# A change to a kernel

A Trainium2 kernel in raw Bass. Each change is traced through the code before it is run; then its result is given, and at the end why.

## The inputs

From the reference program:

~~~python
kernel_name = 'mk_sandwich_d2_jaxref_r8_0dda1b'
~~~

The reference program's inputs, by name, type and shape:

~~~text
L0_attn_x: float32 [2, 2048, 128]
L0_attn_Wq: float32 [128, 128]
L0_attn_Wk: float32 [128, 128]
L0_attn_Wv: float32 [128, 128]
L0_attn_Wo: float32 [128, 128]
L0_attn_lq1: float32 [8]
L0_attn_lk1: float32 [8]
L0_attn_lq2: float32 [8]
L0_attn_lk2: float32 [8]
L0_attn_ln_g: float32 [16]
L0_attn_ln_b: float32 [16]
L0_ffn_w_up: float32 [512, 128]
L0_ffn_w_down: float32 [128, 512]
L1_attn_ln_weight: float32 [128]
L1_attn_ln_bias: float32 [128]
L1_attn_k_weight: float32 [512, 128]
L1_attn_q_weight: float32 [512, 128]
L1_attn_bias: float32 [128]
L1_ffn_gate_w: float32 [32, 128]
L1_ffn_gate_bias: float32 [32]
L1_ffn_expert_gate: float32 [32, 64, 128]
L1_ffn_expert_up: float32 [32, 64, 128]
L1_ffn_expert_down: float32 [32, 128, 64]
L1_ffn_shared_gate: float32 [128, 128]
L1_ffn_shared_up: float32 [128, 128]
L1_ffn_shared_down: float32 [128, 128]
~~~

## The kernel

This version passes the check below. Parts that the changes do not touch are left out, as marked.

~~~python
import concourse.bass as bass
from concourse import mybir
# ... lines 3 to 8 stand in the diff
AX = mybir.AxisListType
RMAX = bass.bass_isa.ReduceOp.max
RADD = bass.bass_isa.ReduceOp.add
P = 128
B = 2
N = 2048
NT = B * N // P
TB = NT // B
H = 8
S2 = 16
D = 8
DV = 16
# ... lines 21 to 26 left out
RING = 4
SAFE = 40.0
ONE = 1
LAM_INIT = 0.8 - 0.6 * 2.718281828459045 ** (-0.3 * 12)
class Chain:
    def __init__(self, eng, sem, base=0):
        self.eng, self.sem, self.base, self.n = eng, sem, base, 0
# ... lines 34 to 37 left out
class Semaphores:
# ... lines 39 to 48 left out
    def start(self, eng):
        for handle in self.from_one:
            eng.sem_inc(handle, ONE)
# ... lines 52 to 55 left out
            def _(pool):
                for handle in self.handles:
                    pool.sem_clear(handle)
# ... lines 59 to 131 left out
def attention_layer(nc, a, sb, pb, sem, xs, o_all, ident, identb, DEBUG=None):
    with ExitStack() as ctx:
# ... lines 134 to 141 left out
        st = sbt("st", [P, NT, 6], F32)
# ... lines 143 to 147 left out
        xnT = sbt("xnT", [P, 2, P], F32)
# ... lines 149 to 169 left out
        low = sbt("low", [P, RING - 1, 1024], BF16)
# ... lines 171 to 201 left out
        carried = sem("carried")
# ... lines 203 to 220 left out
        low_done = [sem(f"low_done{s}") for s in range(RING - 1)]
# ... lines 222 to 226 left out
        with nc.Block() as block:
            @block.sync
            def _(sp):
                for c in range(4):
                    sp.dma_start(xs[:, 8 * c:8 * c + 8, :], a["x"][:, 8 * c:8 * c + 8, :]).then_inc(loaded, 16)
                sp.dma_start(wqkv[:], a["wqkv"]).then_inc(loaded, 16)
                sp.dma_start(sel[:], a["sel"]).then_inc(loaded, 16)
                sp.dma_start(ident[:], a["ident"]).then_inc(loaded, 16)
                sp.dma_start(lqk[:], a["lqk"].partition_broadcast(P)).then_inc(loaded, 16)
            @block.gpsimd
            def _(pool):
                pool.memset(q_rows[:], 0.0).then_inc(preset, 1)
                pool.memset(k_rows[:], 0.0).then_inc(preset, 1)
                pool.memset(V[:], 0.0).then_inc(preset, 1)
                pool.memset(qts[:], 0.0).then_inc(preset, 1)
                pool.memset(vts32[:], 0.0).then_inc(preset, 1)
                pool.wait_ge(preset, 5)
                pool.memset(vts32[:, :, 3 * DV:3 * DV + 1], 1.0).then_inc(preset, 1)
                pool.memset(k_rows[:, :, :, SH:SH + 3], 1.0).then_inc(preset, 1)
                pool.memset(V[:, :, :, 3 * DV:3 * DV + 1], 1.0).then_inc(preset, 1)
                sem.start(pool)
            @block.scalar
            def _(act):
                act.wait_ge(lam_sum, 1)
                act.activation(lam4[:, 2:4], lam4[:, 0:2], ACT.Exp).then_inc(lam_exp, 1)
                act.wait_ge(mv_ready, 1)
                act.activation(rstd[:], var[:], ACT.Sqrt).then_inc(rstd_done, 1)
            @block.vector
            def _(dve):
# ... lines 256 to 260 left out
                dve.tensor_reduce(lam4[:, 0:2], lqk[:, 0::2, :], AX.X, ALU.add).then_inc(lam_sum, 1)
                for tile in tiles(dve):
                    dve.bn_stats(tile(st), tile(xs)).then_inc(dve_done, 1)
# ... lines 264 to 272 left out
                for tile in tiles(dve):
                    dve.tensor_scalar(tile(xn), tile(xs), tile(mean),
                                      tile(rstd), ALU.subtract, ALU.mult).then_inc(dve_done, 1)
                ch.n += NT
                dve.wait_ge(dve_done, ch.n)
        with nc.Fori(0, B) as b:
            with ExitStack() as pctx, nc.Block() as block:
# ... lines 280 to 292 left out
                def _(sp):
                    with sp.Fori(0, HB) as k:
                        for s in range(2):
                            sp.wait_ge(xT_ready[s], ONE + b * HB + k)
                            sp.dma_start(xslot[:, s, :], xn[:, bass.ds(b * TB + 2 * k + s, 1), :]
                                         .rearrange("p a d -> p (a d)")).then_inc(x_in[s], 16)
# ... lines 299 to 325 left out
                def _(act):
                    def front(t, s, used):
                        act.wait_ge(xT_ready[s], ONE + used + 1)
                        act.copy(xnT[:, s, :], ps_x[s][:, 0:P]).then_inc(xT_copied[s], 1)
# ... lines 330 to 333 left out
                        act.copy(qkv[:, s, P:3 * P], ps_qkv[s][:, P:3 * P]).then_inc(qkv_copied[s], 1)
# ... lines 335 to 339 left out
                    def back(t, s, used):
                        act.wait_ge(split_done[s], ONE + used + 1)
                        act.sem_inc(carried, 1)
# ... lines 343 to 351 left out
                def _(dve):
                    def front(t, s, used):
# ... lines 354 to 361 left out
                        dve.tensor_tensor(rest[:, s, :], qkv[:, s, :], hi, ALU.subtract).then_inc(build_chain, 1)
# ... lines 363 to 365 left out
                        dve.tensor_tensor(lo, rest[:, s, :], mid, ALU.subtract).then_inc(split_done[s], 1)
# ... lines 367 to 387 left out
                    dve.tensor_reduce(bound[:, 0:1], nall[:, 0:S2], AX.X, ALU.max).then_inc(bound_chain, 1)
# ... lines 389 to 399 left out
                def _(pool):
                    with pool.Fori(0, HB) as k:
                        for s in range(2):
# ... lines 403 to 406 left out
                            pool.sem_inc(carried, 1)
# ... lines 408 to 411 left out
                    pool.sem_inc(carried, 1)
                    pool.partition_all_reduce(nall[:], nmax[:], P, RMAX).then_inc(nall_ready, 1)
            with ExitStack() as pctx, nc.Block() as block:
# ... lines 415 to 418 left out
                def _(pe):
                    m = pe.value_load(state_i[0:1, 0:1], min_val=0, max_val=1)
                    with pe.If(pe.value_load(state_i[0:1, 1:2], min_val=0, max_val=1) > 0):
                        for i in range(2):
                            with pe.Fori(0, H) as h:
                                head = m * HEADS + i * H + h
                                pe.wait_ge(keys_masked, head + 1)
                                pe.sem_inc(carried, 1)
# ... lines 427 to 436 left out
                        pe.sem_inc(carried, 1)
# ... lines 438 to 442 left out
                def _(dve):
                    m = dve.value_load(state_i[0:1, 0:1], min_val=0, max_val=1)
                    with dve.If(dve.value_load(state_i[0:1, 1:2], min_val=0, max_val=1) > 0):
                        for i in range(2):
                            dve.memset(kts[:], 0.0).then_inc(shift_chain, 1)
                            dve.wait_ge(shift_chain, m * 6 + i + 1)
                            dve.sem_inc(carried, 1)
# ... lines 450 to 475 left out
                def _(act):
                    m = act.value_load(state_i[0:1, 0:1], min_val=0, max_val=1)
                    with act.If(act.value_load(state_i[0:1, 1:2], min_val=0, max_val=1) > 0):
                        act.wait_ge(shift_T, m + 1)
                        act.copy(low[0:3 * S2, 0:2, :].rearrange("p r n -> p (r n)"),
                                 ps_m[0][0:3 * S2, 0:N // 2].bitcast(BF16)).then_inc(shift_copied, 1)
                @block.sync
                def _(sp):
                    m = sp.value_load(state_i[0:1, 0:1], min_val=0, max_val=1)
                    with sp.If(sp.value_load(state_i[0:1, 1:2], min_val=0, max_val=1) > 0):
                        sp.wait_ge(shift_copied, m + 1)
                        for j in range(3):
                            for i in range(2):
                                row = j * S2 + i * H
                                sp.dma_start(QT[ROW * i + SH + j:ROW * i + SH + j + 1, :, :],
                                             low[row:row + H, 0:2, :]).then_inc(shift_rows, 16)
                        sp.wait_ge(shift_rows, (m + 1) * 6 * 16)
                        sp.sem_inc(carried, 1)
            with ExitStack() as pctx, nc.Block() as block:
# ... lines 495 to 502 left out
                def _(sp):
                    with sp.Fori(0, H) as h:
                        with sp.Fori(0, 2) as qp:
# ... lines 506 to 514 left out
                            for c in range(4):
# ... lines 516 to 523 left out
                                sp.dma_start(vts32[:, c, 0:DV],
                                             V32[:, RING * c + RING - 1, bass.ds(h * DV, DV)]).then_inc(v_in[c], 16)
                            load_q(1)
                @block.tensor
                def _(pe):
# ... lines 529 to 541 left out
                    def values(u, x):
# ... lines 543 to 559 left out
                        pe.wait_ge(low_done[slot], U * (G // RING) + x // RING + 1)
                        for i in range(2):
                            high = prob[:, slot, 512 * i:512 * (i + 1)].bitcast(BF16)[:, 1::2]
# ... lines 563 to 605 left out
                def _(act):
# ... lines 607 to 614 left out
                    def evacuate(u, r):
# ... lines 616 to 619 left out
                        act.copy(stack[:, 0:512], ps_o[:, 0, :]).then_inc(evac0, 1)
# ... lines 621 to 635 left out
                def _(dve):
                    def lows(u, x):
# ... lines 638 to 642 left out
                        dve.tensor_tensor(low[:, slot, :], prob[:, slot, :], prob[:, slot, :].bitcast(BF16)[:, 1::2],
                                          ALU.subtract).then_inc(low_done[slot], 1)
# ... lines 645 to 650 left out
                    def normalise(u, r):
# ... lines 652 to 655 left out
                        dve.reciprocal(rec[:], tot[:, :, DV]).then_inc(norm_chain, 1)
# ... lines 657 to 663 left out
                        dve.tensor_tensor(o_all[:, bass.ds(U * 8 + r * 4, 4), :], onrm[:, 0:4, :], ot[:],
                                          ALU.subtract).then_inc(norm_chain, 1)
# ... lines 666 to 679 left out
                        for x in range(7, G + 7):
                            step(u, x)
                    for x in range(7, G):
                        step(NU - 1, x)
                    evacuate(NU - 1, 1)
                    normalise(NU - 1, 1)
FF = 512
NK3 = 512
KF = FF // P
CH = 512
CT = CH // P
NC = B * N // CH
# ... lines 692 to 697 stand in the diff
    chain = sem(name + "_dve")
    var_ready = sem(name + "_var_ready")
    rstd_done = sem(name + "_rstd_done")
    shifted = sem(name + "_shifted")
    with nc.Block() as block:
        @block.vector
        def _(dve):
            ch = Chain(dve, chain)
            mean_rstd(dve, ch, st, mean, var, tmp)
            if factor is not None:
                ch(dve.tensor_tensor(var, var, factor, ALU.mult))
                ch(dve.tensor_tensor(var, var, factor, ALU.mult))
            dve.tensor_scalar(var, var, 1e-5, None, ALU.add).then_inc(var_ready, 1)
            dve.wait_ge(rstd_done, 1)
            ch(dve.reciprocal(rstd, rstd))
# ... lines 713 to 715 left out
            for g in range(NT // 8):
                dve.wait_ge(shifted, 8 * (g + 1))
                for t in range(8 * g, 8 * g + 8):
                    dve.scalar_tensor_tensor(xs[:, t, :], y[:, t, :], rstd[:, t:t + 1], xs[:, t, :],
                                             ALU.mult, ALU.add).then_inc(chain, 1)
                ch.n += 8
                if not last:
                    dve.wait_ge(chain, ch.n)
                    for t in range(8 * g, 8 * g + 8):
                        dve.bn_stats(st[:, t, :], xs[:, t, :]).then_inc(chain, 1)
                    ch.n += 8
            dve.wait_ge(chain, ch.n)
        @block.scalar
        def _(act):
            act.wait_ge(var_ready, 1)
            act.activation(rstd, var, ACT.Sqrt).then_inc(rstd_done, 1)
            act.wait_ge(var_ready, 2)
            for t in range(NT):
                act.activation(xs[:, t, :], xs[:, t, :], ACT.Identity, bias=tmp[:, t:t + 1], scale=1.0) \
                    .then_inc(shifted, 1)
def later_layers(nc, a, sem, xs, o_all, ident, identb, out):
    with ExitStack() as ctx:
# ... lines 738 to 740 left out
        st = sbt("stats", [P, NT, 6])
# ... lines 742 to 745 left out
        scale = sbt("scale2", [P, NT])[:]
        scalars = (mean, var, tmp, rstd)
        slot = sbt("slot", [P, 2, CT, P])
        xT = sbt("xT", [P, 2, CH])
# ... lines 750 to 752 left out
        wg = sbt("wg", [P, EALL * P])
        wu = sbt("wu", [P, EALL * P])
        wd = sbt("wd", [P, EALL, P])
# ... lines 756 to 761 left out
        carried = sem("carried_later")
# ... lines 763 to 772 left out
        with nc.Block() as block:
            @block.sync
            def _(sp):
                sp.dma_start(wo[:], a["wo"]).then_inc(w_in, 16)
                sp.dma_start(lng[:], a["lng"]).then_inc(w_in, 16)
                sp.dma_start(lnb[:], a["lnb"]).then_inc(w_in, 16)
                sp.dma_start(wg[:], a["wg"]).then_inc(moe_in, 16)
                sp.dma_start(wu[:], a["wu"]).then_inc(moe_in, 16)
                sp.dma_start(wd[:], a["wd"]).then_inc(moe_in, 16)
                sp.dma_start(gw[:], a["gw"]).then_inc(moe_in, 16)
                sp.dma_start(gbias[:], a["gb"].partition_broadcast(P)).then_inc(moe_in, 16)
                sp.dma_start(esel_f[:], a["esel"]).then_inc(esel_in, 16)
            @block.vector
            def _(dve):
                ch = Chain(dve, g_chain)
                ch(dve.tensor_reduce(gsum[:], o_all[:], AX.X, ALU.add))
                ch(dve.tensor_scalar(gsum[:], gsum[:], 1.0 / DV, None, ALU.mult))
                ch(dve.tensor_tensor(o_all[:], o_all[:], bc(gsum[:], n_g, DV), ALU.subtract))
                dve.wait_ge(g_sq, 1)
                ch(dve.tensor_reduce(gvar[:], gsq[:], AX.X, ALU.add))
                dve.tensor_scalar(gvar[:], gvar[:], 1.0 / DV, 1e-5, ALU.mult, ALU.add).then_inc(g_var, 1)
                dve.wait_ge(esel_in, 16)
                ch(dve.tensor_copy(esel[:], esel_f[:]))
                dve.wait_ge(g_rstd, 1)
                ch(dve.reciprocal(grstd[:], grstd[:]))
            @block.scalar
            def _(act):
                act.wait_ge(g_chain, 3)
                act.activation(gsq[:], o_all[:], ACT.Square).then_inc(g_sq, 1)
                act.wait_ge(g_var, 1)
                act.activation(grstd[:], gvar[:], ACT.Sqrt).then_inc(g_rstd, 1)
        group.close()
        def slots(name, from_one=False):
            return [sem(f"{name}{s}", ONE if from_one else 0) for s in range(2)]
        with ExitStack() as pctx, nc.Block() as block:
# ... lines 808 to 810 left out
            y_ready, y_copied, stat = slots("p1_y", True), slots("p1_yc", True), sem("p1_stat")
# ... lines 812 to 814 left out
            def _(sp):
                sem.start(sp)
            @block.vector
            def _(dve):
# ... lines 819 to 826 left out
                def back(c, s, used):
                    dve.wait_ge(y_copied[s], ONE + used + 1)
                    for t in range(CT):
                        dve.bn_stats(st[:, CT * c + t:CT * c + t + 1, :], y[:, CT * c + t:CT * c + t + 1, :]) \
                            .then_inc(stat, 1)
# ... lines 832 to 836 left out
                dve.wait_ge(stat, NT)
# ... lines 838 to 855 left out
            def _(act):
                act.wait_ge(w_in, 48)
                def front(c, s, used):
                    act.wait_ge(t_ready[s], ONE + used + 1)
                    act.wait_ge(y_ready[s], ONE + used)
                    act.activation(xT[:, s, :], ps_t[s][:], ACT.Identity, bias=lnb[:], scale=lng[:]) \
                        .then_inc(t_copied[s], 1)
                def back(c, s, used):
                    act.wait_ge(y_ready[s], ONE + used + 1)
                    act.sem_inc(carried, 1)
                    act.copy(y[:, bass.ds(CT * c, CT), :].rearrange("p t d -> p (t d)"), ps_y[s][:]) \
                        .then_inc(y_copied[s], 1)
                two_ahead(act, front, back, NC)
        add_normalised(nc, sem, "res1", xs, y, st, scalars)
        small = sem("l2_small")
        with ExitStack() as l2:
# ... lines 872 to 874 left out
            down = sb2("down", [P, KF, P])
# ... lines 876 to 884 left out
            loaded, chain, asum_ready, aall_ready, sqrt_in, sqrt_out = (sem("l2_" + n) for n in (
                "loaded", "chain", "asum", "aall", "sqrt_in", "sqrt_out"))
            with nc.Block() as block:
                @block.sync
                def _(sp):
                    sp.dma_start(up[:], a["up"]).then_inc(loaded, 16)
                    sp.dma_start(down[:], a["down"]).then_inc(loaded, 16)
                @block.gpsimd
                def _(pool):
                    pool.memset(ones[:], 1.0)
                    pool.wait_ge(asum_ready, 1)
                    pool.partition_all_reduce(aall[:], asum[:], P, RADD).then_inc(aall_ready, 1)
                @block.scalar
                def _(act):
                    act.wait_ge(sqrt_in, 1)
                    act.activation(rstd, scale, ACT.Sqrt).then_inc(sqrt_out, 1)
                    act.wait_ge(small, 1)
                    act.activation(scale, tmp, ACT.Sqrt).then_inc(small, 1)
                @block.vector
                def _(dve):
                    ch = Chain(dve, chain)
                    mean_rstd(dve, ch, st, mean, var, tmp)
                    dve.tensor_scalar(scale, var, 1e-5, None, ALU.add).then_inc(sqrt_in, 1)
# ... lines 908 to 928 left out
            with ExitStack() as pctx, nc.Block() as block:
# ... lines 930 to 934 left out
                t_ready, t_copied, h_done, sum_done, y_ready = (
                    slots("p2_" + n, True) for n in ("t", "tc", "hd", "sum", "y"))
                y_copied, stat, r_copied = sem("p2_yc", ONE), sem("p2_stat"), sem("p2_rc", ONE)
                @block.sync
                def _(sp):
                    sem.start(sp)
                @block.vector
                def _(dve):
# ... lines 943 to 955 left out
                    def statistics(c, s, used):
                        dve.wait_ge(y_copied, ONE + c + 1)
                        dve.tensor_copy(rms[:, bass.ds(CT * c, CT)], ps_r[:, 0:CT]).then_inc(r_copied, 1)
                        for t in range(CT):
                            dve.bn_stats(st[:, bass.ds(CT * c + t, 1), :], y[:, bass.ds(CT * c + t, 1), :]) \
                                .then_inc(stat, 1)
                    two_ahead(dve, front, back, NC, statistics)
                    dve.wait_ge(stat, NT)
                @block.tensor
                def _(pe):
                    def front(c, s, used):
# ... lines 967 to 972 left out
                        for k in range(KF):
                            pe.wait_ge(h_done[1 - s], ONE + (used + s) * KF)
                            pe.matmul(ps_h[:, k, :], up[:, k * P:(k + 1) * P], xT[:, s, :], start=True, stop=True) \
                                .then_inc(h_ready[s], 1)
                    def back(c, s, used):
                        pe.wait_ge(h_done[s], ONE + (used + 1) * KF)
# ... lines 979 to 991 left out
                def _(act):
                    def front(c, s, used):
                        act.wait_ge(t_ready[s], ONE + used + 1)
                        act.copy(xT[:, s, :], ps_t[:]).then_inc(t_copied[s], 1)
                        act.wait_ge(y_ready[s], ONE + used)
                        for k in range(KF):
                            act.wait_ge(h_ready[s], used * KF + k + 1)
                            act.activation(hid[:, s, k, :], ps_h[:, k, :], ACT.Gelu).then_inc(h_done[s], 1)
                        act.wait_ge(h_done[s], ONE + (used + 1) * KF)
                        act.wait_ge(sum_done[1 - s], ONE + used + s)
                        act.activation(hsq[:], hid[:, s, :, :], ACT.Square).then_inc(sq_done[s], 1)
                    def back(c, s, used):
                        act.wait_ge(y_ready[s], ONE + used + 1)
                        act.sem_inc(carried, 1)
# ... lines 1006 to 1011 left out
                def _(act):
                    act.wait_ge(q, 1)
                    act.activation(rms[:], rms[:], ACT.Sqrt).then_inc(q, 1)
                @block.vector
                def _(dve):
                    dve.tensor_scalar(rms[:], rms[:], 1.0 / FF, None, ALU.mult).then_inc(q, 1)
                    dve.wait_ge(q, 2)
                    ch = Chain(dve, q, 2)
                    ch(dve.tensor_scalar(rms[:], rms[:], 1e-8, None, ALU.add))
                    ch(dve.reciprocal(rms[:], rms[:]))
            add_normalised(nc, sem, "res2", xs, y, st, scalars, rms[:])
        third_layer(nc, a, sem, xs, y, o_all, st, scalars, scale, slot, xT, ident, slots, carried)
        add_normalised(nc, sem, "res3", xs, y, st, scalars)
        experts(nc, a, sem, xs, y, st, scalars, scale, slot, xT, ident, identb, slots,
                wg, wu, wd, gw, gbias, esel, moe_in, carried)
        add_normalised(nc, sem, "res4", xs, y, st, scalars, last=True)
# ... lines 1028 to 1030 left out
            def _(sp):
                for c in range(4):
                    sp.dma_start(out[:, 8 * c:8 * c + 8, :], xs[:, 8 * c:8 * c + 8, :]).then_inc(stored, 16)
                sp.wait_ge(stored, 64)
def third_layer(nc, a, sem, xs, y, o_all, st, scalars, scale, slot, xT, ident, slots, carried):
    mean, var, tmp, rstd = scalars
    with ExitStack() as l3:
# ... lines 1038 to 1049 left out
        loaded, kc, pc, kt_ready, zs, shift_ready, xn_ready, squares = (sem("l3_" + n) for n in (
# ... lines 1051 to 1053 left out
        with ExitStack() as pctx, nc.Block() as block:
            ps_k = pctx.enter_context(nc.psum_tensor("p3_k", [P, NK3], F32))
            @block.sync
            def _(sp):
                sp.dma_start(kw[:], a["kw"]).then_inc(loaded, 16)
                sp.dma_start(qw[:], a["qw"]).then_inc(loaded, 16)
                for dst, n in ((bias3, "bias3"), (w3, "w3"), (b3, "b3")):
                    sp.dma_start(dst[:], a[n].partition_broadcast(P)).then_inc(loaded, 16)
            @block.vector
            def _(dve):
# ... lines 1064 to 1067 left out
                dve.tensor_scalar(kn[:], kn[:], 1e-24, None, ALU.max).then_inc(pc, 1)
                dve.wait_ge(pc, 2)
# ... lines 1070 to 1073 left out
                dve.tensor_scalar(scale, var, 1e-5, None, ALU.add).then_inc(pc, 1)
                dve.wait_ge(pc, 4)
# ... lines 1076 to 1078 left out
                dve.tensor_scalar(tmp, tmp, 1e-12, None, ALU.add).then_inc(pc, 1)
                dve.wait_ge(pc, 6)
                ch(dve.reciprocal(tmp, tmp))
                ch(dve.tensor_tensor(scale, rstd, tmp, ALU.mult))
                dve.scalar_tensor_tensor(tmp, mean, -1.0, scale, ALU.mult, ALU.mult).then_inc(shift_ready, 1)
# ... lines 1084 to 1093 left out
                dve.tensor_scalar(zn[:], zn[:], 1e-24, None, ALU.max).then_inc(pc, 1)
                dve.wait_ge(pc, 8)
                ch(dve.reciprocal(zn[:], zn[:]))
            @block.scalar
            def _(act):
# ... lines 1099 to 1102 left out
                for i, (n, root) in enumerate(((kn[:], kn[:]), (scale, rstd), (tmp, tmp))):
                    act.wait_ge(pc, 2 * i + 1)
                    act.activation(root, n, ACT.Sqrt).then_inc(pc, 1)
                act.wait_ge(kt_ready, 1)
                act.copy(kT[:], ps_k[:]).then_inc(kt_ready, 1)
                act.wait_ge(shift_ready, 1)
                for t in range(NT):
                    act.activation(y[:, t, :], xs[:, t, :], ACT.Identity, bias=tmp[:, t:t + 1],
                                   scale=scale[:, t:t + 1]).then_inc(xn_ready, 1)
# ... lines 1112 to 1114 left out
                act.wait_ge(pc, 7)
                act.activation(zn[:], zn[:], ACT.Sqrt).then_inc(pc, 1)
            @block.tensor
            def _(pe):
                pe.wait_ge(kc, 4)
                for k in range(KF):
                    last = pe.transpose(ps_k[:, k * P:(k + 1) * P], kw[:, k, :], ident[:])
                last.then_inc(kt_ready, 1)
# ... lines 1123 to 1125 left out
        with ExitStack() as pctx, nc.Block() as block:
# ... lines 1127 to 1134 left out
            def _(sp):
                sem.start(sp)
            @block.vector
            def _(dve):
# ... lines 1139 to 1151 left out
                def third(c, s, used):
                    dve.wait_ge(ln_m_done[s], used + 1)
                    dve.tensor_tensor(d_all[:, bass.ds(c, 1), :].rearrange("p a n -> p (a n)"), ln_p[:, s, :],
                                      s_sb[:, s, :], ALU.subtract).then_inc(d_done[s], 1)
# ... lines 1156 to 1172 left out
            def _(act):
                def front(c, s, used):
                    act.wait_ge(t_ready[s], ONE + used + 1)
                    act.copy(xT[:, s, :], ps_t[:]).then_inc(t_copied[s], 1)
                def back(c, s, used):
# ... lines 1178 to 1180 left out
                    act.activation(ln_p[:, s, :], s_sb[:, s, :], ACT.Ln, bias=1.0, scale=1.0).then_inc(lns, 1)
# ... lines 1182 to 1186 left out
        with ExitStack() as pctx, nc.Block() as block:
# ... lines 1188 to 1191 left out
            stat = sem("p3c_stat")
# ... lines 1193 to 1195 left out
            def _(sp):
                sem.start(sp)
            @block.gpsimd
            def _(pool):
                pool.memset(half_b[:], 0.5).then_inc(hb, 1)
            @block.scalar
            def _(act):
                act.wait_ge(hb, 1)
                for c in range(NC):
                    act.activation(d_all[:, c, :], d_all[:, c, :], ACT.Tanh, scale=0.25).then_inc(ac, 1)
                act.wait_ge(ac, NC)
                def first(c, s, used):
# ... lines 1208 to 1211 left out
                    act.sem_inc(carried, 1)
# ... lines 1213 to 1218 left out
                def third(c, s, used):
                    act.wait_ge(x_ready[s], ONE + used + 1)
                    act.sem_inc(carried, 1)
# ... lines 1222 to 1225 left out
            def _(dve):
# ... lines 1227 to 1229 left out
                def second(c, s, used):
                    dve.wait_ge(w8_done[s], used + 1)
                    dve.wait_ge(x_ready[s], ONE + used)
                    dve.scalar_tensor_tensor(pw[:, s, :],
                                             d_all[:, bass.ds(c, 1), :].rearrange("p a n -> p (a n)"),
                                             0.7853981633974483,
                                             w_2[:, s, :], ALU.add, ALU.mult).then_inc(pw_done[s], 1)
                def third(c, s, used):
                    dve.wait_ge(x_copied[s], ONE + used + 1)
                    for t in range(CT):
                        dve.bn_stats(st[:, bass.ds(CT * c, CT), :][:, t:t + 1, :],
                                     y[:, bass.ds(CT * c, CT), :][:, t:t + 1, :]).then_inc(stat, 1)
                pipelined3(dve, first, second, third, NC)
                dve.wait_ge(stat, NT)
            @block.tensor
            def _(pe):
                with pe.Fori(0, NC // 2) as k:
                    for s in range(2):
                        pe.wait_ge(pw_done[s], ONE + k + 1)
                        pe.wait_ge(x_copied[s], ONE + k)
                        for t in range(CT):
                            for j in range(KF):
                                last = pe.matmul(ps_x[s][:, t * P:(t + 1) * P], pw[:, s, j * CH + t * P:j * CH + (t + 1) * P],
                                                 qw[:, j, :], start=(j == 0), stop=(j == KF - 1))
                        last.then_inc(x_ready[s], 1)
        xc, xp = sem("l3_xc"), sem("l3_xp")
        with nc.Block() as block:
            @block.scalar
            def _(act):
                act.wait_ge(xp, 1)
                act.activation(zn[:], zn[:], ACT.Sqrt).then_inc(xp, 1)
            @block.vector
            def _(dve):
                ch = Chain(dve, xc)
                mean_rstd(dve, ch, st, mean, var, tmp)
# ... lines 1265 to 1268 left out
                ch(dve.reciprocal(zn[:], zn[:]))
# ... lines 1270 to 1272 left out
                ch.n += NT
                dve.wait_ge(xc, ch.n)
                for t in range(NT):
                    dve.bn_stats(st[:, t, :], y[:, t, :]).then_inc(xc, 1)
                ch.n += NT
                dve.wait_ge(xc, ch.n)
def experts(nc, a, sem, xs, y, st, scalars, scale, slot, xT, ident, identb, slots,
            wg, wu, wd, gw, gbias, esel, moe_in, carried):
    mean, var, tmp, rstd = scalars
    NG, TOPK, BIG = 4, 8, 3.0e38
    EG = E // NG
# ... lines 1284 to 1290 stand in the diff
        eq = sb4("eq", [P, NT, E])
        m1 = sb4("m1", [P, NT * NG])
        m2 = sb4("m2", [P, NT * NG])
        cnt = sb4("cnt", [P, NT * NG])
        rank = sb4("rank", [P, NT, NG])
        cmp = sb4("cmp", [P, NT, NG])
        top8 = sb4("top8", [P, NT, TOPK])
        wsum = sb4("wsum", [P, NT])
# ... lines 1299 to 1319 stand in the diff
            ps_t = [pctx.enter_context(nc.psum_tensor(f"p4_t{s}", [P, CH], F32)) for s in range(2)]
# ... lines 1321 to 1327 stand in the diff
            @block.vector
            def _(dve):
                with dve.Fori(0, NC // 2) as k:
                    for s in range(2):
                        dve.wait_ge(t_ready[s], ONE + k)
                        for t in range(CT):
                            i = CT * (2 * k + s) + t
                            last = dve.tensor_scalar(slot[:, s, t, :], xs[:, bass.ds(i, 1), :].rearrange("p a d -> p (a d)"),
                                                     mean[:, bass.ds(i, 1)], rstd[:, bass.ds(i, 1)],
                                                     ALU.subtract, ALU.mult)
                        last.then_inc(xn_ready[s], 1)
            @block.tensor
            def _(pe):
                def front(c, s, used):
                    pe.wait_ge(xn_ready[s], used + 1)
                    pe.wait_ge(t_copied[s], ONE + used)
                    for t in range(CT):
                        last = pe.transpose(ps_t[s][:, t * P:(t + 1) * P], slot[:, s, t, :], ident[:])
                    last.then_inc(t_ready[s], 1)
                def back(c, s, used):
                    pe.wait_ge(t_copied[s], ONE + used + 1)
                    for t in range(CT):
                        last = pe.matmul(ps_l[s][:, t * E:(t + 1) * E], xT[:, s, t * P:(t + 1) * P], gw[:],
# ... lines 1351 to 1354 left out
            def _(act):
                def front(c, s, used):
                    act.wait_ge(t_ready[s], ONE + used + 1)
                    act.wait_ge(l_ready[s], ONE + used)
                    act.wait_ge(all_copied[s], ONE + used)
                    act.copy(xT[:, s, :], ps_t[s][:]).then_inc(t_copied[s], 1)
                def back(c, s, used):
                    act.wait_ge(l_ready[s], ONE + used + 1)
                    act.sem_inc(carried, 1)
                    act.activation(sc[:, bass.ds(CT * c, CT), :].rearrange("p t e -> p (t e)"),
                                   ps_l[s][:, 0:CT * E], ACT.Sigmoid).then_inc(sig_done, 1)
                two_ahead(act, front, back, NC)
            @block.gpsimd
            def _(pool):
                with pool.Fori(0, NC // 2) as k:
# ... lines 1370 to 1376 stand in the diff
            rc = sem("p4_rc")
            @block.vector
            def _(dve):
                ch = Chain(dve, rc)
                def g3(v):
                    return v[:].rearrange("p t (g e) -> p (t g) e", g=NG)
                def gb3(v):
                    return v[:].rearrange("p (n a) -> p n a", a=1).to_broadcast([P, NT * NG, EG])
                ch(dve.tensor_tensor(cho[:], sc[:],
                                     gbias[:].rearrange("p (a e) -> p a e", a=1).to_broadcast([P, NT, E]), ALU.add))
                ch(dve.tensor_reduce(m1[:], g3(cho), AX.X, ALU.max))
                ch(dve.tensor_tensor(g3(eq), g3(cho), gb3(m1), ALU.is_equal))
                ch(dve.tensor_reduce(cnt[:], g3(eq), AX.X, ALU.add))
                ch(dve.scalar_tensor_tensor(work[:], eq[:], -BIG, cho[:], ALU.mult, ALU.add))
                ch(dve.tensor_reduce(m2[:], g3(work), AX.X, ALU.max))
                ch(dve.tensor_scalar(cnt[:], cnt[:], 1.5, None, ALU.is_gt))
                ch(dve.copy_predicated(m2[:], cnt[:].bitcast(I32), m1[:]))
# ... lines 1394 to 1419 left out
                ch(dve.tensor_reduce(wsum[:], sc[:], AX.X, ALU.add))
                ch(dve.tensor_scalar(wsum[:], wsum[:], 1e-20, None, ALU.add))
                ch(dve.reciprocal(wsum[:], wsum[:]))
# ... lines 1423 to 1426 left out
                ch(dve.tensor_tensor(sc[:], sc[:], wparts[:, :, 0, :], ALU.subtract))
                ch(dve.tensor_copy(wparts[:, :, 1, :], sc[:]))
                dve.tensor_tensor(wparts[:, :, 2, :], sc[:], wparts[:, :, 1, :], ALU.subtract).then_inc(wp_ready, 1)
            @block.tensor
            def _(pe):
                pe.wait_ge(wp_ready, 1)
                for t in range(NT):
                    g = t // 8
                    if t % 8 == 0 and g >= 2:
                        pe.wait_ge(w_copied, g - 1)
                    pe.transpose(ps_w[g % 2][0:3 * E, (t % 8) * P:(t % 8 + 1) * P],
                                 wparts[:, t, :, :].rearrange("p j e -> p (j e)"), identb[:]).then_inc(w_ready, 1)
            @block.scalar
            def _(act):
                for g in range(NT // 8):
                    act.wait_ge(w_ready, 8 * (g + 1))
                    act.copy(wT[:, g * 1024:(g + 1) * 1024], ps_w[g % 2][0:3 * E, :]).then_inc(w_copied, 1)
        with ExitStack() as pctx, nc.Block() as block:
            def pt(name):
                return [pctx.enter_context(nc.psum_tensor(f"{name}{s}", [P, CH], F32)) for s in range(2)]
# ... lines 1447 to 1453 stand in the diff
            stat = sem("p5_stat")
            USES = (EALL - EALL // 2, EALL // 2)
            def uses(c, e):
                return e % 2, c * USES[e % 2] + e // 2
            def w_uses(c, e):
                return c * (EP // 2) + e // 2
            @block.sync
            def _(sp):
# ... lines 1462 to 1490 stand in the diff
                    for t in range(CT):
                        last = pe.transpose(ps_t[:, t * P:(t + 1) * P], fT[:, t * P:(t + 1) * P], ident[:])
# ... lines 1493 to 1537 stand in the diff
        def sb(name, shape, dt):
            return ctx.enter_context(nc.sbuf_tensor(name, shape, dt))
        xs = sb("xs", [P, NT, P], F32)
        o_all = sb("o_all", [P, B * H * NQC * CT, DV], F32)
        ident = sb("ident_sb", [P, P], F32)
        identb = sb("identb", [P, P], BF16)
        with Semaphores(nc) as sem:
            attention_layer(nc, a, sb, None, sem, xs, o_all, ident, identb)
        with Semaphores(nc) as sem:
            later_layers(nc, a, sem, xs, o_all, ident, identb, out)
def kernel(**inputs):
    import numpy as np
# ... lines 1550 to 1557 left out
    esel = np.zeros((3 * E, EP * P), np.float32)
# ... lines 1559 to 1561 left out
    arrays = {
        "x": f["L0_attn_x"].reshape(B * N, P),
# ... lines 1564 to 1568 left out
        "up": f["L0_ffn_w_up"].T, "down": tiles(f["L0_ffn_w_down"].T),
# ... lines 1570 to 1572 left out
        "wg": np.concatenate([f["L1_ffn_expert_gate"].reshape(-1, P), f["L1_ffn_shared_gate"]]).T,
        "wu": np.concatenate([f["L1_ffn_expert_up"].reshape(-1, P), f["L1_ffn_shared_up"]]).T,
        "wd": tiles(np.concatenate([f["L1_ffn_expert_down"].transpose(0, 2, 1).reshape(-1, P),
# ... lines 1576 to 1581 left out
    out = nc.dram_tensor("out", (B * N, P), F32, kind="ExternalOutput").ap()
    program(nc, a, out.rearrange("(t p) d -> p t d", p=P))
    r = run_bass_kernel_spmd(nc, [{"in_" + k: v for k, v in arrays.items()}], core_ids=[0])
    return r.results[0]["out"].reshape(B, N, P)
~~~

## The check

Each version is built for the chip and then run in the instruction-level simulator with its race detector on. The run must end, and the outputs must be finite and agree with the reference within bounds. A version can fail by a data race, a semaphore race, a deadlock, NaN or inf, wrong values, a read of memory that it has not written, or a refusal by the build. The simulator fills memory that was never written with NaN and refuses most reads of bytes that still belong to an earlier tile.

## Change 1, to the kernel above

~~~diff
--- before.py
+++ after.py
@@ -3,6 +3,7 @@
 from contextlib import ExitStack
 F32 = mybir.dt.float32
 BF16 = mybir.dt.bfloat16
+F16 = mybir.dt.float16
 I32 = mybir.dt.int32
 ALU = mybir.AluOpType
 ACT = mybir.ActivationFunctionType
@@ -692,6 +693,8 @@
 E = 32
 EP = E // 2
 EALL = EP + 1
+X_SCALE = 256.0
+W_SCALE = 1024.0
 TWO_OVER_PI = 0.6366197723675814
 def add_normalised(nc, sem, name, xs, y, st, scalars, factor=None, last=False):
     mean, var, tmp, rstd = scalars
@@ -1284,7 +1287,16 @@
     with ExitStack() as l4:
         def sb4(name, shape, dt=F32):
             return l4.enter_context(nc.sbuf_tensor(name, shape, dt))
-        xnT = sb4("xnT_all", [P, B * N])
+        x_h = sb4("x_h", [P, 2, B * N], F16)
+        wg_h = sb4("wg_h", [P, 2, EALL * P], F16)
+        wu_h = sb4("wu_h", [P, 2, EALL * P], F16)
+        wd_h = sb4("wd_h", [P, 2, EALL * P], F16)
+        wmax = sb4("wmax", [P, 3])
+        wmax_all = sb4("wmax_all", [P, 3])
+        w_scale = sb4("w_scale", [P, 3])
+        g_scale = sb4("g_scale", [P, 1])
+        h_scale = sb4("h_scale", [P, 1])
+        f_scale = sb4("f_scale", [P, 1])
         sc = sb4("sc", [P, NT, E])
         cho = sb4("cho", [P, NT, E])
         work = sb4("work", [P, NT, E])
@@ -1299,21 +1311,51 @@
         wparts = sb4("wparts", [P, NT, 3, E], BF16)
         wT = sb4("wT", [3 * E, B * N], BF16)
         silu = sb4("silu", [P, 2, CH])
+        x32 = silu
         prod = sb4("prod", [P, 2, CH])
         hT = sb4("hT", [P, 2, CH])
+        hh = sb4("hh", [P, 2, CH], F16)
+        hl = sb4("hl", [P, 2, CH], F16)
         fT = sb4("fT", [P, CH])
-        pc, chain = sem("l4_pc"), sem("l4_chain")
+        pc, chain, max_ready, scale_ready, w_high = (sem("l4_" + n) for n in (
+            "pc", "chain", "max", "scale", "w_high"))
         with nc.Block() as block:
             @block.scalar
             def _(act):
                 act.wait_ge(pc, 1)
                 act.activation(rstd, scale, ACT.Sqrt).then_inc(pc, 1)
+                act.wait_ge(scale_ready, 1)
+                for i, (w, w_h) in enumerate(((wg[:], wg_h), (wu[:], wu_h),
+                                              (wd[:].rearrange("p e d -> p (e d)"), wd_h))):
+                    act.activation(w_h[:, 0, :], w, ACT.Copy, scale=w_scale[:, i:i + 1]).then_inc(w_high, 1)
+            @block.gpsimd
+            def _(pool):
+                pool.wait_ge(max_ready, 1)
+                pool.partition_all_reduce(wmax_all[:], wmax[:], P, RMAX).then_inc(max_ready, 1)
             @block.vector
             def _(dve):
                 ch = Chain(dve, chain)
                 mean_rstd(dve, ch, st, mean, var, tmp)
                 dve.tensor_scalar(scale, var, 1e-5, None, ALU.add).then_inc(pc, 1)
                 dve.wait_ge(moe_in, 16 * 5)
+                wd_flat = wd[:].rearrange("p e d -> p (e d)")
+                for i, w in enumerate((wg[:], wu[:], wd_flat)):
+                    ch(dve.tensor_reduce(wmax[:, i:i + 1], w, AX.X, ALU.max, apply_absolute_value=True))
+                dve.tensor_scalar(wmax[:], wmax[:], 1e-12, 1e12, ALU.max, ALU.min).then_inc(max_ready, 1)
+                dve.wait_ge(max_ready, 2)
+                ch(dve.tensor_scalar(wmax[:].bitcast(I32), wmax_all[:].bitcast(I32), 0x7F800000, None,
+                                     ALU.bitwise_and))
+                ch(dve.reciprocal(w_scale[:], wmax[:]))
+                ch(dve.tensor_scalar(h_scale[:], w_scale[:, 0:1], 0.25 / (X_SCALE * W_SCALE), None, ALU.mult))
+                ch(dve.tensor_scalar(g_scale[:], wmax[:, 0:1], 1.0 / (X_SCALE * W_SCALE), None, ALU.mult))
+                ch(dve.tensor_tensor(f_scale[:], wmax[:, 0:1], wmax[:, 1:2], ALU.mult))
+                ch(dve.tensor_scalar(f_scale[:], f_scale[:], 4.0 / W_SCALE, None, ALU.mult))
+                ch(dve.tensor_tensor(f_scale[:], f_scale[:], wmax[:, 2:3], ALU.mult))
+                dve.tensor_scalar(w_scale[:], w_scale[:], W_SCALE, None, ALU.mult).then_inc(scale_ready, 1)
+                for i, (w, w_h) in enumerate(((wg[:], wg_h), (wu[:], wu_h), (wd_flat, wd_h))):
+                    dve.wait_ge(w_high, i + 1)
+                    ch(dve.scalar_tensor_tensor(w_h[:, 1, :], w, w_scale[:, i:i + 1], w_h[:, 0, :],
+                                                ALU.mult, ALU.subtract))
                 dve.wait_ge(pc, 2)
                 ch(dve.reciprocal(rstd, rstd))
         with ExitStack() as pctx, nc.Block() as block:
@@ -1321,7 +1363,7 @@
             ps_l = [pctx.enter_context(nc.psum_tensor(f"p4_l{s}", [P, CH], F32)) for s in range(2)]
             xn_ready = slots("p4_xn")
             t_ready, t_copied, l_ready, all_copied = (slots("p4_" + n, True) for n in ("t", "tc", "l", "all"))
-            sig_done = sem("p4_sig")
+            sig_done, x_chain = sem("p4_sig"), sem("p4_x")
             @block.sync
             def _(sp):
                 sem.start(sp)
@@ -1370,7 +1412,16 @@
                     for s in range(2):
                         pool.wait_ge(t_copied[s], ONE + k + 1)
                         pool.sem_inc(carried, 1)
-                        pool.tensor_copy(xnT[:, bass.ds((2 * k + s) * CH, CH)], xT[:, s, :]).then_inc(all_copied[s], 1)
+                        pool.tensor_scalar(x32[:, s, :], xT[:, s, :], X_SCALE, None, ALU.mult) \
+                            .then_inc(x_chain, 1)
+                        pool.wait_ge(x_chain, 3 * (2 * k + s) + 1)
+                        pool.sem_inc(carried, 1)
+                        pool.tensor_copy(x_h[:, 0, bass.ds((2 * k + s) * CH, CH)], x32[:, s, :]).then_inc(x_chain, 1)
+                        pool.wait_ge(x_chain, 3 * (2 * k + s) + 2)
+                        pool.sem_inc(carried, 1)
+                        pool.tensor_tensor(x_h[:, 1, bass.ds((2 * k + s) * CH, CH)], x32[:, s, :],
+                                           x_h[:, 0, bass.ds((2 * k + s) * CH, CH)], ALU.subtract) \
+                            .then_inc(all_copied[s], 1)
         with ExitStack() as pctx, nc.Block() as block:
             ps_w = [pctx.enter_context(nc.psum_tensor(f"p4_w{s}", [P, 1024], BF16)) for s in range(2)]
             wp_ready, w_ready, w_copied = sem("p4_wp"), sem("p4_w"), sem("p4_wc")
@@ -1447,7 +1498,8 @@
             ps_g, ps_u, ps_w = pt("p5_g"), pt("p5_u"), pt("p5_w")
             ps_f = pctx.enter_context(nc.psum_tensor("p5_f", [P, CH], F32))
             ps_t = pctx.enter_context(nc.psum_tensor("p5_t", [P, CH], F32))
-            g_ready, u_ready, w_ready = (slots("p5_" + n) for n in ("g", "u", "w"))
+            g_ready, u_ready, w_ready, high_done, low_done = (
+                slots("p5_" + n) for n in ("g", "u", "w", "high", "low"))
             silu_done, prod_done, h_done, down_done = (
                 slots("p5_" + n, True) for n in ("silu", "prod", "h", "down"))
             f_copied, ft_ready, ft_copied = (sem("p5_" + n, ONE) for n in ("fc", "ft", "ftc"))
@@ -1462,29 +1514,34 @@
                 sem.start(sp)
             @block.tensor
             def _(pe):
+                def product(out, w_h, e, high, low, start=True, stop=True):
+                    w = slice(e * P, (e + 1) * P)
+                    pe.matmul(out, w_h[:, 0, w], high, start=start, stop=False)
+                    pe.matmul(out, w_h[:, 0, w], low, start=False, stop=False)
+                    return pe.matmul(out, w_h[:, 1, w], high, start=False, stop=stop)
                 def down(c, e):
                     s, n = uses(c, e)
-                    pe.wait_ge(h_done[s], ONE + n + 1)
-                    pe.matmul(ps_f[:], wd[:, e, :], hT[:, s, :], start=(e == 0), stop=(e == EP)) \
+                    pe.wait_ge(low_done[s], n + 1)
+                    product(ps_f[:], wd_h, e, hh[:, s, :], hl[:, s, :], start=(e == 0), stop=(e == EP)) \
                         .then_inc(down_done[s], 1)
                 with pe.Fori(0, NC) as c:
-                    x_c = xnT[:, bass.ds(c * CH, CH)]
+                    high, low = (x_h[:, i:i + 1, bass.ds(c * CH, CH)].rearrange("p a n -> p (a n)")
+                                 for i in range(2))
                     for e in range(EALL):
                         s, n = uses(c, e)
                         pe.wait_ge(silu_done[s], ONE + n)
-                        pe.matmul(ps_g[s][:], wg[:, e * P:(e + 1) * P], x_c, start=True, stop=True) \
-                            .then_inc(g_ready[s], 1)
+                        product(ps_g[s][:], wg_h, e, high, low).then_inc(g_ready[s], 1)
                         pe.wait_ge(prod_done[s], ONE + n)
-                        pe.matmul(ps_u[s][:], wu[:, e * P:(e + 1) * P], x_c, start=True, stop=True) \
-                            .then_inc(u_ready[s], 1)
+                        product(ps_u[s][:], wu_h, e, high, low).then_inc(u_ready[s], 1)
                         if e < EP:
                             pe.wait_ge(h_done[s], ONE + n)
                             pe.matmul(ps_w[s][:], esel[:, e * P:(e + 1) * P], wT[:, bass.ds(c * CH, CH)],
                                       start=True, stop=True).then_inc(w_ready[s], 1)
-                        if e == 1:
+                        if e == 2:
                             pe.wait_ge(f_copied, ONE + c)
-                        if e >= 1:
-                            down(c, e - 1)
+                        if e >= 2:
+                            down(c, e - 2)
+                    down(c, EP - 1)
                     down(c, EP)
                     pe.wait_ge(f_copied, ONE + c + 1)
                     pe.wait_ge(ft_copied, ONE + c)
@@ -1493,45 +1550,57 @@
                     last.then_inc(ft_ready, 1)
             @block.scalar
             def _(act):
+                def high(c, e):
+                    s, n = uses(c, e)
+                    act.wait_ge(h_done[s], ONE + n + 1)
+                    act.wait_ge(down_done[s], ONE + n)
+                    act.copy(hh[:, s, :], hT[:, s, :]).then_inc(high_done[s], 1)
                 with act.Fori(0, NC) as c:
                     for e in range(EALL):
                         s, n = uses(c, e)
                         act.wait_ge(g_ready[s], n + 1)
                         act.wait_ge(prod_done[s], ONE + n)
-                        act.activation(silu[:, s, :], ps_g[s][:], ACT.Silu).then_inc(silu_done[s], 1)
+                        act.activation(silu[:, s, :], ps_g[s][:], ACT.Silu, scale=g_scale[:]) \
+                            .then_inc(silu_done[s], 1)
+                        if e >= 1:
+                            high(c, e - 1)
+                    high(c, EP)
                     s, n = uses(c, EP)
                     act.wait_ge(down_done[s], ONE + n + 1)
                     act.wait_ge(ft_ready, ONE + c)
-                    act.copy(fT[:], ps_f[:]).then_inc(f_copied, 1)
+                    act.activation(fT[:], ps_f[:], ACT.Copy, scale=f_scale[:]).then_inc(f_copied, 1)
                     act.wait_ge(ft_ready, ONE + c + 1)
                     act.sem_inc(carried, 1)
                     act.copy(y[:, bass.ds(CT * c, CT), :].rearrange("p t d -> p (t d)"), ps_t[:]) \
                         .then_inc(ft_copied, 1)
             @block.vector
             def _(dve):
+                def low(c, e):
+                    s, n = uses(c, e)
+                    dve.wait_ge(high_done[s], n + 1)
+                    dve.tensor_tensor(hl[:, s, :], hT[:, s, :], hh[:, s, :], ALU.subtract).then_inc(low_done[s], 1)
                 with dve.Fori(0, NC) as c:
                     for e in range(EALL):
                         s, n = uses(c, e)
                         dve.wait_ge(silu_done[s], ONE + n + 1)
                         dve.wait_ge(u_ready[s], n + 1)
+                        dve.tensor_tensor(prod[:, s, :], ps_u[s][:], silu[:, s, :], ALU.mult) \
+                            .then_inc(prod_done[s], 1)
+                        if e >= 1:
+                            low(c, e - 1)
+                        dve.wait_ge(prod_done[s], ONE + n + 1)
                         if e < EP:
-                            dve.tensor_tensor(prod[:, s, :], ps_u[s][:], silu[:, s, :], ALU.mult) \
-                                .then_inc(prod_done[s], 1)
-                            dve.wait_ge(prod_done[s], ONE + n + 1)
                             dve.wait_ge(w_ready[s], w_uses(c, e) + 1)
-                            dve.wait_ge(down_done[s], ONE + n)
-                            dve.tensor_tensor(hT[:, s, :], ps_w[s][:], prod[:, s, :], ALU.mult) \
+                            dve.scalar_tensor_tensor(hT[:, s, :], ps_w[s][:], h_scale[:], prod[:, s, :],
+                                                     ALU.mult, ALU.mult).then_inc(h_done[s], 1)
+                        else:
+                            dve.tensor_scalar(hT[:, s, :], prod[:, s, :], h_scale[:], None, ALU.mult) \
                                 .then_inc(h_done[s], 1)
-                        else:
-                            dve.wait_ge(down_done[s], ONE + n)
-                            dve.tensor_tensor(prod[:, s, :], ps_u[s][:], silu[:, s, :], ALU.mult) \
-                                .then_inc(prod_done[s], 1)
-                            dve.wait_ge(prod_done[s], ONE + n + 1)
-                            dve.tensor_copy(hT[:, s, :], prod[:, s, :]).then_inc(h_done[s], 1)
+                    low(c, EP)
                     dve.wait_ge(ft_copied, ONE + c + 1)
                     for t in range(CT):
-                        dve.bn_stats(st[:, bass.ds(CT * c + t, 1), :], y[:, bass.ds(CT * c + t, 1), :]) \
-                            .then_inc(stat, 1)
+                        dve.bn_stats(st[:, bass.ds(CT * c, CT), :][:, t:t + 1, :],
+                                     y[:, bass.ds(CT * c, CT), :][:, t:t + 1, :]).then_inc(stat, 1)
                 dve.wait_ge(stat, NT)
 def program(nc, a, out):
     with ExitStack() as ctx:
~~~

### Trace

1. Hunks in the diff's order.
 - `F16` dtype, and constants `X_SCALE`, `W_SCALE`.
 - `xnT` [P, 4096] F32 is removed; `x_h`, `wg_h`, `wu_h`, `wd_h` in F16 and the small tiles `wmax`, `wmax_all`, `w_scale`, `g_scale`, `h_scale`, `f_scale` are added.
 - `x32 = silu` alias; `hh`, `hl` in F16; semaphores `l4_max`, `l4_scale`, `l4_w_high`.
 - First experts block: ACT makes the high weight halves, Pool does a partition max, DVE computes scales and low halves.
 - Router block: new semaphore `x_chain` ("p4_x"); the one Pool copy becomes three Pool operations, with waits on `x_chain`.
 - Expert block: `high_done`, `low_done`; `product` of three matmuls; `down` lags by two experts; ACT `high`, DVE `low`; scales applied; the waits on `down_done` leave DVE.

2. Space. `xnT` was 16384 bytes per partition, and `x_h` is 2·4096·2 = 16384, so they cancel. Each weight pair is 2·2176·2 = 8704, three make 26112. `hh` and `hl` are 2048 each. Growth is about 30 KiB. The printed large tiles live here (`xs` 16, `y` 16, `o_all` about 16, weights 25.5, `slot` and `xT` 8, `sc`/`cho`/`work`/`eq` 16, `wparts` 6, `wT` 8, `silu`/`prod`/`hT` 12, `fT` 2, `x_h` 16, halves 25.5, `hh`/`hl` 4) come to about 171 KiB, with `y` taken at [P, NT, P] F32. The Trainium skill's SBUF page gives about 208 KiB usable. Some allocations are left out, yet there is clear room for them.

3. Are the new operands legal? The Pool operations read `xT` and `x32` and write `x_h`, all SBUF, so the rule that Pool cannot touch PSUM is kept. The matmuls take F16 on both sides and write F32 PSUM of 512 columns, one bank. `scalar_tensor_tensor(hT, ps_w, h_scale, prod)` has one tensor input in PSUM and one in SBUF. `wmax[:].bitcast(I32)` with `bitwise_and` is a 4-byte raw operation. Nothing printed stands against these.

4. First block, scales. Does DVE read `wmax_all` before Pool writes it? `max_ready` goes to 1 from the DVE clamp; Pool waits for 1, reduces and raises it to 2; `dve.wait_ge(max_ready, 2)` follows. The overwrite of `wmax` comes after that same wait, so Pool's read is over. The three reductions pass through `ch`, so the clamp follows them. `h_scale` reads `w_scale` before the in-place multiply, and every scale step before that multiply goes through `ch`.

5. Do ACT and DVE cross over in that block? DVE raises `pc` to 1 at the start; ACT writes `rstd`, raises `pc` to 2, then waits for `scale_ready` 1, which the last scale operation raises. ACT then raises `w_high` to 1, 2, 3, and DVE waits for `i + 1` in turn. DVE's reads of `w_scale` follow `w_high` ≥ 1, which ACT raises only after `scale_ready`. There is no cycle, and this block ends.

6. Router block, Pool, trip k=0, s=0. The semaphore `x_chain` is fresh and made with no base, so it starts at 0.
 - `pool.wait_ge(t_copied[s], ONE + k + 1)` needs 2, met after ACT's first copy.
 - `pool.tensor_scalar(x32[:, 0, :], ...)` `.then_inc(x_chain, 1)`: value 1.
 - `pool.wait_ge(x_chain, 3 * (2 * k + s) + 1)` needs 1: met.
 - `pool.tensor_copy(x_h[:, 0, ...], ...)` `.then_inc(x_chain, 1)`: value 2.
 - The second wait needs 2: met.
 - `pool.tensor_tensor(x_h[:, 1, ...], ...)` ends `.then_inc(all_copied[s], 1)`: `all_copied[0]` becomes 2, and `x_chain` stays 2.

7. Trip k=0, s=1. The factor in the waits is 3 per chunk. Do three increments per chunk reach `x_chain`?
 - `tensor_scalar` on slot 1 raises `x_chain` from 2 to 3.
 - `pool.wait_ge(x_chain, 3 * (2 * k + s) + 1)` needs 3·1 + 1 = 4.
 - The next increment of `x_chain` belongs to the `tensor_copy` behind this wait on the same queue.
 - The `pool.sem_inc(carried, 1)` lines raise another semaphore, and `all_copied[s]` is another one too.
 The Pool loop body stands whole in the diff and every increment of `x_chain` is in it; the name is created in this block, and the printed ACT, DVE and PE streams of the block do not use it. The value stays 3 against 4, so Pool stops here. For a middle trip (k=2, s=0), the wait would need 13 against 9 available; for the last (k=3, s=1), 22 against 15. The gap only grows.

8. Could some start value make up the gap? `from_one` handles begin at `ONE`, but `x_chain` is made as `sem("p4_x")`, the form used for `sig_done` and for sequences counted from 0. Even a base of 1 would allow slot 1's first wait (4) and its second (5), and then fail at chunk 2, where 7 is needed against 6. Two increments per trip cannot keep up with a step of three.

9. What the other engines do then. ACT `front` waits `all_copied[s], ONE + used`. For chunk 0 and chunk 1 that is 1, met. For chunk 2 on slot 0 it is 2, and Pool supplied that. For chunk 3 on slot 1 it is 2, while `all_copied[1]` stays 1, so ACT stops as well. PE and DVE then run out of `t_copied[1]` and `t_ready[1]`. The block has no other route to its end.

10. Does a race come earlier in this block? `x32` is `silu`, which nothing printed uses before the expert block. In chunk 0 the copy waits for `x32`, and the subtraction waits for the copy. Chunk 1 writes `x32` slot 1 only. ACT's rewrite of `xT[0]` waits on `all_copied[0]`, raised after the third operation. No unordered access is met before the stop.

11. Expert block, briefly, though it would not be reached. `down` waits `low_done`; `low` waits `high_done`; `high` waits `h_done` and the previous `down_done`. At e=16 PE issues `down(c, 14)`, then `down(c, 15)` and `down(c, 16)`, so each expert is summed once, with `start` at e=0 and `stop` at e=16. `hl` is rewritten only after `high_done`, which stands behind `down_done`. No cycle appears there.

12. Forecast: the first block completes, then Pool stalls on its second chunk at `x_chain` 3 against 4, on every schedule, and ACT follows at chunk 3. The stall depends on no data and no timing. A build refusal could come before it, and steps 2 and 3 give no ground for one. A deadlock is forecast.

Verdict before the run: it deadlocks (chance of passing: 2 in 100).

### Result

The version deadlocked.

~~~text
DeadlockException: Deadlock detected!
simulate(): machine quiescent with 22 timeline(s) still parked — deadlock:
  Core 0: PL waits for an instruction of its own.
  The program has branches, so an instruction said to be still to come may never run.
  Core 0: PL is stuck at I-6272 (EventSemaphore, just before kernel.py:1419): p4_x (Sem150) is 3 and must be >= 4. PL I-6235 (TensorScalarPtr, kernel.py:1415) adds 1 on each pass of its loop, and PL is stuck in that loop at I-6272; 3 more instructions would add to it.
  Core 0: PE is stuck at I-6099 (Matmult, kernel.py:1392): p4_tc1 (Sem144) is 2 and must be >= 3. ACT I-6189 (TensorCopy, kernel.py:1402) would add 1, but ACT is stuck at it; 1 more instruction would add to it.
  Core 0: SP is stuck at I-6305 (EventSemaphore): barrier_Pool_Activation_PE_DVE_SP_release (Sem97) is 0 and must be >= 1. PL I-6308 (EventSemaphore) would add 4, but comes 12 instructions after I-6272, where PL is stuck; 5 more instructions wo
~~~

## Trying a fix

Step 7 found it: `p4_x` is `x_chain`, 3 against the 4 needed at chunk 1. PE's `p4_tc1`, 2 against 3, is downstream; the message is cut in SP's line. The waits must step by the two increments per chunk, since the third operation already signals `all_copied[s]`.

~~~diff
--- before.py
+++ after.py
@@ -1415,8 +1415,8 @@
                         pool.tensor_scalar(x32[:, s, :], xT[:, s, :], X_SCALE, None, ALU.mult) \
                             .then_inc(x_chain, 1)
-                        pool.wait_ge(x_chain, 3 * (2 * k + s) + 1)
+                        pool.wait_ge(x_chain, 2 * (2 * k + s) + 1)
                         pool.sem_inc(carried, 1)
                         pool.tensor_copy(x_h[:, 0, bass.ds((2 * k + s) * CH, CH)], x32[:, s, :]).then_inc(x_chain, 1)
-                        pool.wait_ge(x_chain, 3 * (2 * k + s) + 2)
+                        pool.wait_ge(x_chain, 2 * (2 * k + s) + 2)
                         pool.sem_inc(carried, 1)
                         pool.tensor_tensor(x_h[:, 1, bass.ds((2 * k + s) * CH, CH)], x32[:, s, :],
~~~

Chunk n now waits for 2n + 1 and 2n + 2, exactly the counts reached by its own scaling and copy; the last waits need 15 and 16. Reuse of `x32` and `xT` stays ordered through `all_copied[s]` and ACT. No space or semaphore is added. The remaining risk is the expert block, which has not yet run: its F16 ranges and its lagged `low` and `down`. Their waits recount without a cycle, so a pass is likely. Chance of passing: 90 in 100.

The patched version passed the check.

The run confirms that the stall is gone, that the expert block ends, and that the outputs agree with the reference; the patched version was not run on a chip. The patch cures the fault: the last waits, 15 and 16, equal the counts reached. It gives up nothing of the change, and the printed lines show no other `x_chain` wait to mend. The run tests the change only as a whole, so no single hunk is proven.

## Why change 1 failed

The deciding rule comes from the code: a wait that the increments before it leave short, and whose other increments all stand behind it on its own queue, is never met. Before the change Pool made one copy between `t_copied[s]` and `all_copied[s]`, with no running count to keep. A chip would hang too (not run); the Trainium skill's hang-debugging page names unsatisfiable semaphore waits as a usual cause.

The trace in hindsight. The forecast was right. Step 7 decided it. Its later pairs recount correctly, 13 against 9 and 22 against 15, as does step 8's 7 against 6. Step 2 rested partly on allocations left out, and its growth recounts to 26112 + 4096 = 30208 bytes plus small tiles. Step 9's order for PE and DVE depends on the body of `two_ahead`, which is left out; the message confirms the PE stall and, in PE's line, the ACT stall. The run reached the simulator, so the build doubts of steps 2 and 3 are settled for the failing version. Step 11's expert block was not reached by that run; the patched version leaves it unchanged and passed.

To carry over. When one operation in a loop is split into several that wait on a running semaphore count, count the increments of that semaphore in one step of the index that the wait multiplies (here one chunk, 2 * k + s) and compare them with the factor in the wait; an operation that signals a different semaphore does not count.
